# State-space block, windowed attention and gated attention over 16 sequences

A Trainium2 kernel in raw Bass, and a series of changes to it. Each change is traced through the code, then its result is given.

The kernel keeps the residual stream `X` and its normalised copy `Z` in SBUF and passes 16 sequences through a state-space block, then through attention stages. Each engine runs its own queue of named steps from `M_ORDER`, `F_ORDER` or `P_ORDER`, and a step in stage n of the matching `_STAGES` list works on sequence k - n in window k, counted on through both layers in `run_layers`. Every engine has one semaphore for each stage that holds steps of its own, which counts finished steps, starts with a credit of two sequences and is waited on through `at(i, step)`. In the state-space block PE broadcasts B and C rows, VectorE scans, Pool multiplies by C into `m_hc`, and PE sums the eight groups into `bank[1]`. One-time constants are counted on `const_set`: 12 Pool memsets, then one step on ScalarE and three on VectorE.

## The inputs

The reference program's inputs, by name, type and shape:

~~~text
L0_attn_a_resid: float32 [16, 256, 128]
L0_attn_a_norm_w: float32 [128]
L0_attn_a_skip_w: float32 [256, 128]
L0_attn_a_in_w: float32 [256, 128]
L0_attn_a_conv_w: float32 [256, 1, 4]
L0_attn_a_conv_b: float32 [256]
L0_attn_a_wd1: float32 [64, 256]
L0_attn_a_wd2: float32 [256, 64]
L0_attn_a_wd2_b: float32 [256]
L0_attn_a_wb: float32 [16, 256]
L0_attn_a_wc: float32 [16, 256]
L0_attn_a_A_log: float32 [256, 16]
L0_attn_a_W_D: float32 [256]
L0_attn_a_out_w: float32 [128, 256]
L0_attn_b_W: float32 [400, 128]
L0_ffn_wqkv: float32 [2, 128, 1536]
L0_ffn_q_scale: float32 [2, 64]
L0_ffn_k_scale: float32 [2, 64]
L0_ffn_wo: float32 [2, 512, 128]
L0_ffn_ln_g: float32 [2, 128]
L0_ffn_ln_b: float32 [2, 128]
L0_ffn_w1: float32 [2, 128, 682]
L0_ffn_b1: float32 [2, 682]
L0_ffn_w2: float32 [2, 341, 128]
L0_ffn_b2: float32 [2, 128]
~~~

## The kernel

This version passes the check below. Parts that the changes do not touch are left out, as marked.

~~~python
from contextlib import ExitStack
import concourse.bass as bass
from concourse import mybir
P = 128
F32 = mybir.dt.float32
BF16 = mybir.dt.bfloat16
ALU = mybir.AluOpType
ACT = mybir.ActivationFunctionType
AX = mybir.AxisListType
NSEQ, L, D = 16, 256, 128
T = L // P
E, NS, DD, CONV = 256, 16, 64, 4
EC = E // P
GN = 2
NG = NS // GN
H, DH, W = 8, 64, 64
INNER = H * DH
HID = int(D * 4 * 2 / 3)
HC = (HID + P - 1) // P
HR = [min(P, HID - c * P) for c in range(HC)]
PH, PS = 16, 8
PG = PH // 4
LN_EPS = 1e-5
AHEAD = 2
LN_PARTS = 2
LN_PART = NSEQ // LN_PARTS
CALLS = 2
class Stream:
    def __init__(self, sem, steps):
        self.sem, self.steps = sem, steps
        self.index = {s: n for n, s in enumerate(steps)}
        assert len(self.index) == len(steps)
        self.at = 0
        self.credit = AHEAD * len(steps)
    def __call__(self, i, step):
        return (i + (AHEAD - 1)) * len(self.steps) + (self.index[step] + 1)
    def all(self, i):
        return (i + AHEAD) * len(self.steps)
    def done(self, step):
        assert self.steps[self.at % len(self.steps)] == step, (self.steps[self.at % len(self.steps)], step)
        self.at += 1
        return self.sem, 1
class Stages:
    def __init__(self, new_sem, name, order, stages):
        self.order = order.split()
        self.stage = {s: n for n, st in enumerate(stages) for s in st.split()}
        self.streams = [Stream(new_sem(f"{name}_{n}"), mine) if mine else None for n, mine in
                        enumerate([[s for s in self.order if self.stage[s] == n] for n in range(len(stages))])]
    def at(self, i, step):
        stream = self.streams[self.stage[step]]
        return stream.sem, stream(i, step)
    def done(self, step):
        return self.streams[self.stage[step]].done(step)
def run_windows(eng, stages, step, count):
    n = 1 + max(stages.stage.values())
    def window(k, parity, live):
        for s in stages.order:
            lag = stages.stage[s]
            if lag in live:
                step(s, k - lag, (parity - lag) % 2)
    odd = (count - n + 1) % 2
    for k in range(1, n + odd):
        window(k, k % 2, range(min(k, n)))
    with eng.Fori(0, (count - n + 1) // 2) as p:
        for b in range(2):
            window(2 * p + (n + odd + b), (n + odd + b) % 2, range(n))
    for k in range(count + 1, count + n):
        window(k, k % 2, range(k - count, n))
F_STAGES = [
    "zc xT hT qk0 v0 sq0 ve0 v1 ve1 ss0 cl0 rn0 kn0 qa0 qb0 qs0 qk1 sq1 ss1 cl1 rn1 kn1 qa1 qb1 qs1 T00 "
    "Te00 T01 Te01 T10 Te10 T11 Te11",
    "s00 nm00 p00 pT000 pe000 o00 rs00 on00 s01 nm01 p01 pT010 pe010 o01 rs01 on01 s10 nm10 p10 pT100 "
    "pe100 pT101 pe101 o10 rs10 on10 s11 nm11 p11 pT110 pe110 pT111 pe111 o11 rs11 on11",
    "oT0 oe0 oT1 oe1 wo z1 sh hb st mv vv rv zb hn hnT he w1a g0 w1b g1 u1 w1c u0 w2 z2"]
F_ORDER = {
    "dve": "zc hT nm00 z1 ss0 cl0 nm01 rs00 st mv kn0 nm10 qa0 hn on00 ss1 cl1 nm11 pe101 rs01 on01 qs0 kn1 qa1 "
        "u1 rs10 on10 pe111 qs1 u0 rs11 on11 z2",
    "pe": "oT0 xT s00 oT1 qk0 wo pT000 v0 s01 sh o00 v1 s10 pT010 qk1 pT100 s11 pT101 hnT o01 w1a pT110 o10 w1b "
        "pT111 T00 w1c T01 o11 T10 w2 T11",
    "act": "oe0 oe1 p00 sq0 ve0 pe000 hb p01 pe010 p10 sq1 ve1 pe100 he p11 g0 pe110 g1 Te00 Te01 Te10 Te11",
    "pool": "rn0 vv rv qb0 rn1 qb1 zb"}
P_STAGES = [
    "zc xT xTe g abs min exp ln lg cum hg hi r1 mid mid2 lo hgT he v vc q0 qc0 q1 qc1 k0 kc0 k1 kc1",
    "bc00 e00 s00 ab00 u00 m00 rm00 p00 pT00 pe00 o00 bc01 e01 s01 ab01 u01 m01 rm01 p01 pT01 pe01 o01 "
    "bc02 e02 s02 ab02 u02 m02 rm02 p02 pT02 pe02 o02 bc03 e03 s03 ab03 u03 m03 rm03 p03 pT03 pe03 o03 "
    "bc10 e10 s10 ab10 u10 m10 rm10 p10 pT10 pe10 o10 bc11 e11 s11 ab11 u11 m11 rm11 p11 pT11 pe11 o11 "
    "bc12 e12 s12 ab12 u12 m12 rm12 p12 pT12 pe12 o12 bc13 e13 s13 ab13 u13 m13 rm13 p13 pT13 pe13 o13 "
    "ot0",
    "ot1 OT0 rn0 y0 OT1 rn1 y1 x"]
P_ORDER = {
    "dve": "ot1 zc u00 m00 rn0 rm00 y0 u01 m01 rn1 y1 u02 m02 rm01 pe00 min u03 rm02 pe01 m03 lg cum rm03 hg hi "
        "u10 pe02 m10 he rm10 u11 vc r1 pe03 m11 rm11 u12 m12 ot0 pe10 u13 rm12 pe11 m13 mid mid2 rm13 pe12 kc0 pe13 "
        "lo kc1",
    "pe": "bc00 s00 OT0 bc01 s01 OT1 bc02 s02 xT bc03 g s03 bc10 pT00 s10 o00 pT01 s11 o01 pT02 hgT bc11 s12 pT03 v "
        "bc12 s13 o02 o03 pT10 bc13 q0 pT11 o10 q1 pT12 o11 k0 pT13 o12 k1 o13",
    "act": "e00 ab00 e01 ab01 e02 xTe p00 ab02 abs e03 ab03 p01 exp ln ab10 p02 e10 ab11 p03 e11 ab12 e12 p10 "
        "ab13 p11 e13 qc0 p12 qc1 p13",
    "pool": "x"}
M_STAGES = [
    "sq me rr xr xT xTe xe xs skip gate u bc ue hi r1 mid2 z abs exp ln dx",
    "bB0 bC0 a0 c0 bx0 h0 hc0 y0 bB1 bC1 a1 c1 bx1 h1 hc1 y1 bB2 bC2 a2 c2 bx2 h2 hc2 y2 bB3 bC3 a3 c3 bx3 h3 "
    "hc3 y3 bB4 bC4 a4 c4 bx4 h4 hc4 y4 bB5 bC5 a5 c5 bx5 h5 hc5 y5 bB6 bC6 a6 c6 bx6 h6 hc6 bB7 bC7 a7 c7 bx7 "
    "h7 hc7 mid lo delta xx",
    "ys yg out x y6 y7"]
M_ORDER = {
    "dve": "delta lo bx0 h0 bx1 xr h1 ys bx2 h2 yg bx3 h3 x bx4 h4 bx5 h5 ue bx6 h6 r1 bx7 h7",
    "pe": "bB0 bC0 y6 bB1 y7 xT bC1 bB2 bB3 xe bC2 out bC3 bB4 skip bB5 y0 bC4 bB6 u bc y1 bB7 bC5 y2 bC6 z y3 y4 "
        "bC7 y5",
    "act": "mid a0 a1 sq a2 c0 xTe c1 a3 a4 c2 xs c3 a5 gate c4 a6 hi c5 c6 abs a7 exp ln c7 mid2",
    "pool": "me rr hc0 hc1 xx hc2 hc3 hc4 hc5 hc6 dx hc7"}
def run_layers(eng, stages, step, count):
    n = 1 + max(stages.stage.values())
    assert n == 3 and count % 2 == 0
    def window(k, parity, live, layer_of):
        for s in stages.order:
            lag = stages.stage[s]
            if lag in live:
                layer = layer_of(lag)
                step(s, layer, k - lag - layer * count, (parity - lag) % 2)
    for k in (1, 2):
        window(k, k % 2, range(k), lambda lag: 0)
    for layer in range(2):
        with eng.Fori(0, (count - 2) // 2) as p:
            for b in (1, 0):
                window(2 * p + (layer * count + 4 - b), b, range(n), lambda lag: layer)
        if layer == 0:
            for k in (count + 1, count + 2):
                window(k, k % 2, range(n), lambda lag: int(k - lag > count))
    for k in (2 * count + 1, 2 * count + 2):
        window(k, k % 2, range(k - 2 * count, n), lambda lag: 1)
def build(nc, ins, out):
    with ExitStack() as ctx:
        def sb(name, shape, dt=F32):
            return ctx.enter_context(nc.sbuf_tensor(name, shape, dt))
        m_ctx = ExitStack()
        def m_sb(name, shape, dt=F32):
            return m_ctx.enter_context(nc.sbuf_tensor(name, shape, dt))
        def sem(name):
            return ctx.enter_context(nc.semaphore(name))
        bank = [ctx.enter_context(nc.psum_tensor(f"bank{n}", [P, 512], F32)) for n in range(2)]
        pair = [ctx.enter_context(nc.psum_tensor(f"pair{n}", [P, 1024], F32)) for n in range(3)]
        X = sb("X", [P, NSEQ, L])
        Z = sb("Z", [P, NSEQ, L])
# ... lines 144 to 197 left out
        p_g3 = sb("p_g3", [96, 2, L], BF16)
        m_taps = m_sb("m_taps", [P, CONV, E])
        consts += [(m_taps[:], "m_taps")]
        m_inc = m_sb("m_inc", [P, CONV, E])
        m_xT = m_sb("m_xT", [P, CONV - 1 + L])
        m_sq = m_sb("m_sq", [P, T, P])
        m_ss = m_sb("m_ss", [P, T])
        m_rr = m_sb("m_rr", [P, T])
        m_xr = m_sb("m_xr", [P, T, P])
        m_xs = m_sb("m_xs", [P, 2, EC, L])
        m_gate = m_sb("m_gate", [P, 2, EC, L])
        m_u = m_sb("m_u", [DD + 1, L])
        m_r = m_sb("m_r", [96, L])
        m_mid = m_sb("m_mid", [96, L], BF16)
        m_bc = m_sb("m_bc", [96, 2, L], BF16)
        m_t = m_sb("m_t", [P, 3, EC, L])
        m_delta = m_sb("m_delta", [P, 2, EC, L])
        m_dx = m_sb("m_dx", [P, 2, EC, L])
        m_xx = m_sb("m_xx", [P, 2, L])
        m_h = m_sb("m_h", [P, 2, GN, EC, L])
        m_c = m_sb("m_c", [P, 2, GN, L])
        m_hc = m_sb("m_hc", [P, 4, GN, EC, L])
        m_y = m_sb("m_y", [P, EC, L])
        m_yg = m_sb("m_yg", [P, EC, L])
        m_ctx.close()
        f_zc = m_sb("f_zc", [P, L])
        f_z1 = m_sb("f_z1", [P, L])
        f_sq = m_sb("f_sq", [P, 2 * INNER])
        f_ss = m_sb("f_ss", [P, 2 * H])
        f_cs = m_sb("f_cs", [P, 2 * H])
        f_rn = m_sb("f_rn", [P, 2 * H])
        f_kn = m_sb("f_kn", [P, 2, 2 * H, DH])
        f_qa = m_sb("f_qa", [P, 2, 2 * H, DH])
        f_qb = m_sb("f_qb", [P, 2, 2 * H, DH])
# ... lines 232 to 266 left out
        p_y = sb("p_y", [P, T, PH, PS])
        pe_p, act_p, dve_p, pool_p = (Stages(sem, "p_" + e, P_ORDER[e], P_STAGES) for e in ("pe", "act", "dve", "pool"))
        def credit(eng, *streams):
            for s in streams:
                for t in s.streams if isinstance(s, Stages) else [s]:
                    if t:
                        eng.sem_inc(t.sem, t.credit)
        def half(t, k):
            return t[:, 512 * k:512 * k + 512]
        m_x_ps = half(pair[0], 0).rearrange("p (c l) -> p c l", c=EC)
        m_xT_ps = bank[0][:, 0:L]
        m_u_ps = bank[0][0:DD, 0:L]
        m_bc_ps = bank[0][64:96, L:2 * L]
        m_y_ps = bank[1][:].rearrange("p (c l) -> p c l", c=EC)
        m_bx_ps = pair[2][:].rearrange("p (n c l) -> p n c l", n=GN, c=EC)
        def m_bcast(g, k):
            return (half(pair[0], 1) if k else half(pair[1], g % 2)).rearrange("p (n l) -> p n l", n=GN)
        def seq(t, i):
            return t[:, i - 1, :]
        def tiles(ap):
            return ap.rearrange("p (t d) -> p t d", t=T)
        def m_before(stages, i, step, g, back):
            return stages.at(i if g >= back else i - 1, f"{step}{(g - back) % NG}")
        M_LAST = NG - 1
        def m_pe(pe, s, i, b):
            k, g = s.rstrip("0123456789"), int("0" + s[len(s.rstrip("0123456789")):])
            if s == "xT":
                pe.wait_ge(*dve_m.at(i, "xr"))
                pe.wait_ge(*dve_m.at(i - 1, "lo"))
                for t in range(T):
                    mm = nc.tensor.transpose(m_xT_ps[:, t * P:t * P + P], m_xr[:, t, :], ident[:])
            elif s == "xe":
                pe.wait_ge(*act_m.at(i, "xTe"))
                pe.wait_ge(const_set, 15)
                pe.wait_ge(*dve_m.at(i - 1, "delta"))
                for c in range(EC):
                    for j in range(CONV):
                        mm = nc.tensor.matmul(m_x_ps[:, c, :], m_inc[:, j, c * P:c * P + P], m_xT[:, j:j + L],
                                              start=j == 0, stop=j == CONV - 1)
            elif s == "skip":
                pe.wait_ge(*act_m.at(i, "xs"))
                for c in range(EC):
                    mm = nc.tensor.matmul(m_x_ps[:, c, :], mw["skip_w"][:, c * P:c * P + P], m_xT[:, CONV - 1:],
                                          start=True, stop=True)
            elif s == "u" or s == "bc":
                pe.wait_ge(*act_m.at(i, "xs"))
                o, w = (m_u_ps, mw["wd1"]) if s == "u" else (m_bc_ps, mw["wbc"])
                for c in range(EC):
                    mm = nc.tensor.matmul(o, w[:, c, :], m_xs[:, b, c, :], start=c == 0, stop=c == EC - 1)
            elif s == "z":
                pe.wait_ge(const_set, 16)
                pe.wait_ge(*dve_m.at(i, "ue"))
                pe.wait_ge(*act_m.at(i, "gate"))
                for c in range(EC):
                    mm = nc.tensor.matmul(m_x_ps[:, c, :], mw["wd2"][:, c * P:c * P + P], m_u[:], start=True, stop=True)
            elif k == "bB" or k == "bC":
                pe.wait_ge(*dve_m.at(i, "lo"))
                pe.wait_ge(*(m_before(dve_m, i, "bx", g, 2) if k == "bB" else m_before(act_m, i, "c", g, 1)))
                c = "BC".index(k[1])
                for n in range(GN):
                    mm = nc.tensor.matmul(m_bcast(g, c)[:, n, :], sel[:, c * NS + g * GN + n, :], m_bc[:, b, :],
                                          start=True, stop=True)
            elif k == "y":
                pe.wait_ge(*pool_m.at(i, f"hc{g}"))
                if g == 0:
                    pe.wait_ge(*dve_m.at(i - 1, "x"))
                for n in range(GN):
                    mm = nc.tensor.matmul(bank[1][:], ident[:], m_hc[:, g % 4, n].rearrange("p c l -> p (c l)"),
                                          start=g == 0 and n == 0, stop=g == NG - 1 and n == GN - 1)
            elif s == "out":
                pe.wait_ge(*dve_m.at(i, "yg"))
                for t in range(T):
                    for c in range(EC):
                        mm = nc.tensor.matmul(bank[1][:, t * P:t * P + P], m_yg[:, c, t * P:t * P + P],
                                              mw["out_w"][:, c, :], start=c == 0, stop=c == EC - 1)
            mm.then_inc(*pe_m.done(s))
        def m_act(act, s, i, b, z_at):
            k, g = s.rstrip("0123456789"), int("0" + s[len(s.rstrip("0123456789")):])
            if s == "sq":
                act.wait_ge(*pool_m.at(i - 1, "me"))
                for t in range(T):
                    op = nc.scalar.activation(m_sq[:, t, :], tiles(seq(Z, z_at))[:, t, :], ACT.Square,
                                              accum_out=m_ss[:, t:t + 1])
            elif s == "xTe":
                act.wait_ge(*pe_m.at(i, "xT"))
                act.wait_ge(*pe_m.at(i - 1, "skip"))
                op = nc.scalar.activation(m_xT[:, CONV - 1:], m_xT_ps, ACT.Copy, scale=mw["norm_w"][:])
            elif s == "gate":
                act.wait_ge(*pe_m.at(i, "skip"))
                act.wait_ge(*dve_m.at(i - 2, "yg"))
                op = nc.scalar.activation(m_gate[:, b], m_x_ps, ACT.Silu)
                nc.scalar.preload_act_table_set("natural_log_exp_and_others")
            elif s == "xs":
                act.wait_ge(*pe_m.at(i, "xe"))
                act.wait_ge(*dve_m.at(i - 2, "ys"))
                for c in range(EC):
                    op = nc.scalar.activation(m_xs[:, b, c, :], m_x_ps[:, c, :], ACT.Silu, bias=mw["conv_b"][:, c:c + 1])
            elif s == "hi":
                act.wait_ge(*pe_m.at(i, "bc"))
                act.wait_ge(*pe_m.at(i - 2, f"bB{M_LAST}"))
                act.wait_ge(*pe_m.at(i - 2, f"bC{M_LAST}"))
                op = nc.scalar.activation(m_bc[64:96, b], m_bc_ps, ACT.Copy)
            elif s == "mid2":
                act.wait_ge(*dve_m.at(i, "r1"))
                op = nc.scalar.activation(m_bc[32:64, b], m_r[64:96], ACT.Copy)
            elif s == "mid":
                act.wait_ge(*dve_m.at(i - 1, "lo"))
                op = nc.scalar.activation(m_mid[64:96], m_r[64:96], ACT.Copy)
            elif s == "abs":
                act.wait_ge(*pe_m.at(i, "z"))
                op = nc.scalar.activation(m_t[:, 0], m_x_ps, ACT.Abs)
            elif s == "exp":
                act.wait_ge(*act_m.at(i, "abs"))
                op = nc.scalar.activation(m_t[:, 1], m_t[:, 0], ACT.Exp, scale=-1.0)
            elif s == "ln":
                act.wait_ge(*act_m.at(i, "exp"))
                act.wait_ge(*dve_m.at(i - 1, "delta"))
                op = nc.scalar.activation(m_t[:, 2], m_t[:, 1], ACT.Ln, bias=ones[:, 0:1])
            elif k == "a":
                act.wait_ge(const_set, 14)
                act.wait_ge(*dve_m.at(i, "delta"))
                act.wait_ge(*m_before(dve_m, i, "h", g, 2))
                for n in range(GN):
                    for c in range(EC):
                        op = nc.scalar.activation(m_a[:, g % 2, n, c, 1:L], m_delta[:, b, c, 1:L], ACT.Exp,
                                                  scale=m_A[:, c, g * GN + n:g * GN + n + 1])
            elif k == "c":
                act.wait_ge(*pe_m.at(i, f"bC{g}"))
                act.wait_ge(*m_before(pool_m, i, "hc", g, 2))
                op = nc.scalar.activation(m_c[:, g % 2], m_bcast(g, 1), ACT.Copy)
            op.then_inc(*act_m.done(s))
        def m_dve(dve, s, i, b, z_at):
            k, g = s.rstrip("0123456789"), int("0" + s[len(s.rstrip("0123456789")):])
            if s == "xr":
                dve.wait_ge(*pool_m.at(i, "rr"))
                dve.wait_ge(*pe_m.at(i - 1, "xT"))
                for t in range(T):
                    op = nc.vector.tensor_scalar(m_xr[:, t, :], tiles(seq(Z, z_at))[:, t, :], m_rr[:, t:t + 1],
                                                 float(D) ** 0.5, ALU.mult, ALU.mult)
            elif s == "ue":
                dve.wait_ge(*pe_m.at(i, "u"))
                dve.wait_ge(*pe_m.at(i - 1, "z"))
                op = nc.vector.tensor_copy(m_u[0:DD], m_u_ps)
            elif s == "r1":
                dve.wait_ge(*act_m.at(i, "hi"))
                dve.wait_ge(*act_m.at(i - 1, "mid"))
                op = nc.vector.tensor_tensor(m_r[64:96], m_bc_ps, m_bc[64:96, b], ALU.subtract)
            elif s == "lo":
                dve.wait_ge(*act_m.at(i, "mid2"))
                dve.wait_ge(*act_m.at(i, "mid"))
                op = nc.vector.tensor_tensor(m_bc[0:32, b], m_r[64:96], m_mid[64:96], ALU.subtract)
            elif s == "delta":
                dve.wait_ge(*act_m.at(i, "ln"))
                dve.wait_ge(*act_m.at(i - 2, f"a{M_LAST}"))
                op = nc.vector.scalar_tensor_tensor(out=m_delta[:, b], in0=m_x_ps, scalar=0.0, in1=m_t[:, 2],
                                                    op0=ALU.max, op1=ALU.add)
            elif k == "bx":
                dve.wait_ge(*pe_m.at(i, f"bB{g}"))
                dve.wait_ge(*pool_m.at(i, "dx"))
                dve.wait_ge(*m_before(dve_m, i, "h", g, 1))
                op = nc.vector.tensor_tensor(m_bx_ps, m_dx[:, b].unsqueeze(1).broadcast_to([P, GN, EC, L]),
                                             m_bcast(g, 0).unsqueeze(2).broadcast_to([P, GN, EC, L]), ALU.mult)
            elif k == "h":
                dve.wait_ge(*dve_m.at(i, f"bx{g}"))
                dve.wait_ge(*act_m.at(i, f"a{g}"))
                dve.wait_ge(*m_before(pool_m, i, "hc", g, 2))
                flat = "p n c l -> p (n c l)"
                op = nc.vector.tensor_tensor_scan(m_h[:, g % 2].rearrange(flat), m_a[:, g % 2].rearrange(flat),
                                                  pair[2][:], 0.0, ALU.mult, ALU.add)
            elif s == "ys":
                dve.wait_ge(*pe_m.at(i, f"y{M_LAST}"))
                for c in range(EC):
                    op = nc.vector.scalar_tensor_tensor(out=m_y[:, c, :], in0=m_xs[:, b, c, :], scalar=mw["W_D"][:, c:c + 1],
                                                        in1=m_y_ps[:, c, :], op0=ALU.mult, op1=ALU.add)
            elif s == "yg":
                dve.wait_ge(*dve_m.at(i, "ys"))
                dve.wait_ge(*pe_m.at(i - 1, "out"))
                op = nc.vector.tensor_tensor(m_yg[:], m_y[:], m_gate[:, b], ALU.mult)
            elif s == "x":
                dve.wait_ge(*pe_m.at(i, "out"))
                dve.wait_ge(*pool_m.at(i, "xx"))
                op = nc.vector.tensor_tensor(seq(X, z_at), m_xx[:, b], bank[1][:, 0:L], ALU.add)
            op.then_inc(*dve_m.done(s))
        def m_pool(pool, s, i, b, z_at):
            k, g = s.rstrip("0123456789"), int("0" + s[len(s.rstrip("0123456789")):])
            if s == "me":
                pool.wait_ge(*act_m.at(i, "sq"))
                pool.wait_ge(*dve_m.at(i - 1, "xr"))
                op = nc.gpsimd.tensor_tensor(m_rr[:], m_ss[:], eps_sum[:], ALU.add)
            elif s == "rr":
                pool.wait_ge(*pool_m.at(i, "me"))
                op = nc.gpsimd.tensor_tensor(m_rr[:], m_rr[:], mhalf[:, 0:T], ALU.pow)
            elif s == "xx":
                pool.wait_ge(*dve_m.at(i - 2, "x"))
                op = nc.gpsimd.tensor_tensor(m_xx[:, b], seq(X, z_at), seq(Z, z_at), ALU.add)
            elif s == "dx":
                pool.wait_ge(*dve_m.at(i, "delta"))
                pool.wait_ge(*dve_m.at(i - 2, f"bx{M_LAST}"))
                op = nc.gpsimd.tensor_tensor(m_dx[:, b], m_delta[:, b], m_xs[:, b], ALU.mult)
            elif k == "hc":
                pool.wait_ge(*dve_m.at(i, f"h{g}"))
                pool.wait_ge(*act_m.at(i, f"c{g}"))
                pool.wait_ge(*m_before(pe_m, i, "y", g, 4))
                for n in range(GN):
                    op = nc.gpsimd.tensor_tensor(m_hc[:, g % 4, n], m_h[:, g % 2, n],
                                                 m_c[:, g % 2, n].unsqueeze(1).broadcast_to([P, EC, L]), ALU.mult)
            op.then_inc(*pool_m.done(s))
        def ln_dve(dve, k, ready):
            dve.wait_ge(*ready)
            for i in range(NSEQ):
                for t in range(T):
                    op = nc.vector.bn_stats(lst[:, i, t, :], tiles(X[:, i, :])[:, t, :])
                op.then_inc(ln_stats, 1)
            for half_ in range(LN_PARTS):
                dve.wait_ge(ln_stats, k * NSEQ + (half_ + 1) * LN_PART)
                for i in range(half_ * LN_PART, (half_ + 1) * LN_PART):
                    for t in range(T):
                        op = nc.vector.bn_aggr(lmv[:, i, t, :], lst[:, i, t, :])
                op.then_inc(ln_moments, 1)
            for half_ in range(LN_PARTS):
                q = slice(half_ * LN_PART, (half_ + 1) * LN_PART)
                x, z = (v[:, q, :].rearrange("p i (t d) -> p (i t) d", t=T) for v in (X, Z))
                wide = [P, LN_PART * T, D]
                dve.wait_ge(ln_moments, k * LN_PARTS + half_ + 1)
                nc.vector.tensor_tensor(z, x, lmv[:, q, :, 0].rearrange("p i t -> p (i t)").unsqueeze(2)
                                        .broadcast_to(wide), ALU.subtract).then_inc(ln_centred, 1)
                dve.wait_ge(ln_centred, k * LN_PARTS + half_ + 1)
                dve.wait_ge(ln_rstd, k * LN_PARTS + half_ + 1)
                nc.vector.tensor_tensor(z, z, lrs[:, q, :].rearrange("p i t -> p (i t)").unsqueeze(2)
                                        .broadcast_to(wide), ALU.mult).then_inc(ln_z, LN_PART)
        def ln_pool(pool, k):
            for half_ in range(LN_PARTS):
                q = slice(half_ * LN_PART, (half_ + 1) * LN_PART)
                pool.wait_ge(ln_moments, k * LN_PARTS + half_ + 1)
                nc.gpsimd.tensor_tensor(lve[:, q, :], lmv[:, q, :, 1], eps[:].rearrange("p (i t) -> p i t", t=T),
                                        ALU.add).then_inc(ln_var, 1)
                pool.wait_ge(ln_var, k * LN_PARTS + half_ + 1)
                nc.gpsimd.tensor_tensor(lrs[:, q, :].rearrange("p i t -> p (i t)"),
                                        lve[:, q, :].rearrange("p i t -> p (i t)"),
                                        mhalf[:, 0:LN_PART * T], ALU.pow).then_inc(ln_rstd, 1)
        QK = pair[0][:].rearrange("p (x h d) -> p (x h) d", x=2, h=H)
        SC = pair[1][:].rearrange("p (j k) -> p j k", j=4)
        PT_PS = half(pair[2], 0)
        O_PS = half(pair[2], 1)
        KEYS = [(0, P), (P - W, L)]
        def slot(h):
            return (h % 2) * 2 + (h // 2) % 2
        def part_before(t, g):
            return (f"{t}{g - 1}" if g else f"{t - 1}1", 0) if (t, g) != (0, 0) else ("11", 1)
# ... lines 516 to 619 left out
        def f_act(act, s, i, b):
# ... lines 621 to 631 left out
            elif k == "Te":
# ... lines 633 to 635 left out
                T_PS = bank[0][:].rearrange("p (c k) -> p c k", c=4)
# ... lines 637 to 686 left out
        def f_dve(dve, s, i, b, z_at, n):
# ... lines 688 to 690 left out
            if s == "zc":
                dve.wait_ge(*pe_f.at(i - 1, "xT"))
                op = nc.vector.tensor_scalar(f_zc[:], seq(Z, z_at), 1.0, None, ALU.mult)
            elif s == "hT":
                dve.wait_ge(*pe_f.at(i, "xT"))
                dve.wait_ge(*pe_f.at(i - 1, "qk1"))
                dve.wait_ge(*pe_f.at(i - 1, "v1"))
                nc.vector.tensor_copy(f_hT[0:64, :], bank[0][0:64, 0:L])
                op = nc.vector.tensor_copy(f_hT[64:128, 1:L], bank[0][64:128, 0:L - 1])
            elif k == "ss":
                t, = a
                dve.wait_ge(*act_f.at(i, f"sq{t}"))
                op = nc.vector.tensor_reduce(f_ss[:], f_sq[:].rearrange("p (h d) -> p h d", h=2 * H), AX.X, ALU.add)
            elif k == "cl":
# ... lines 705 to 809 left out
        def p_head(g, j):
            return 4 * g + j
        def p_place(g, j):
            return 2 * (g // 2) + j % 2, 2 * (g % 2) + j // 2
        OT_PS = bank[1][:].rearrange("p (g q) -> p g q", g=PG)
        O_HEADS = bank[0][:].rearrange("p (h d) -> p h d", h=PH)
        def p_before(stages, i, step, t, g, back):
            n = PG * t + g - back
            return stages.at(i if n >= 0 else i - 1, f"{step}{n % (T * PG) // PG}{n % PG}")
        P_LAST = f"{T - 1}{PG - 1}"
        def p_pe(pe, s, i, b):
            k, a = s.rstrip("0123456789"), [int(x) for x in s[len(s.rstrip("0123456789")):]]
            if s == "xT":
                pe.wait_ge(*dve_p.at(i, "zc"))
                pe.wait_ge(*dve_p.at(i - 1, "kc1"))
                pe.wait_ge(*dve_p.at(i - 2, "y1"))
                for t in range(T):
                    mm = nc.tensor.transpose(bank[0][:, t * P:t * P + P], p_zc[:, t * P:t * P + P], ident[:])
            elif s == "g":
                pe.wait_ge(*act_p.at(i, "xTe"))
                mm = nc.tensor.matmul(bank[0][0:PH, 0:L], pw["wg"][:], p_xT[:], start=True, stop=True)
            elif s == "hgT":
# ... lines 832 to 847 left out
            elif k == "bc":
                t, g = a
                n = P * (t + 1)
                pe.wait_ge(*dve_p.at(i, "lo"))
                pe.wait_ge(*p_before(act_p, i, "e", t, g, 1))
                for j in range(4):
# ... lines 854 to 883 left out
            elif k == "OT":
                t, = a
                pe.wait_ge(*dve_p.at(i, "ot1"))
                pe.wait_ge(*(dve_p.at(i, "y0") if t else dve_p.at(i, "ot0")))
                for g in range(PG):
                    mm = nc.tensor.transpose(bank[0][:, g * P:g * P + P], p_oT[:, t, g, :], ident[:])
            mm.then_inc(*pe_p.done(s))
        def p_act(act, s, i, b):
            k, a = s.rstrip("0123456789"), [int(x) for x in s[len(s.rstrip("0123456789")):]]
            if s == "xTe":
                act.wait_ge(*pe_p.at(i, "xT"))
                act.wait_ge(*pe_p.at(i - 1, "v"))
                act.wait_ge(*pe_p.at(i - 1, "k1"))
# ... lines 897 to 900 left out
            elif s == "exp":
                act.wait_ge(*act_p.at(i, "abs"))
                op = nc.scalar.activation(p_t[:, 1], p_t[:, 0], ACT.Exp, scale=-1.0)
            elif s == "ln":
                act.wait_ge(*act_p.at(i, "exp"))
                act.wait_ge(*dve_p.at(i - 1, "lg"))
                op = nc.scalar.activation(p_t[:, 2], p_t[:, 1], ACT.Ln, bias=ones[0:PH, 0:1])
# ... lines 908 to 915 left out
            elif k == "e":
                t, g = a
                n = P * (t + 1)
                act.wait_ge(*pe_p.at(i, f"bc{t}{g}"))
                act.wait_ge(*dve_p.at(i, "he"))
                act.wait_ge(*p_before(dve_p, i, "u", t, g, 2))
# ... lines 922 to 941 left out
        def p_dve(dve, s, i, b, z_at):
            k, a = s.rstrip("0123456789"), [int(x) for x in s[len(s.rstrip("0123456789")):]]
            if s == "zc":
                dve.wait_ge(ln_z, 3 * NSEQ)
                dve.wait_ge(*pe_p.at(i - 1, "xT"))
                op = nc.vector.tensor_scalar(p_zc[:], seq(Z, z_at), 1.0, None, ALU.mult)
            elif s == "min":
                dve.wait_ge(*act_p.at(i, "abs"))
                dve.wait_ge(*dve_p.at(i - 1, "hg"))
                op = nc.vector.tensor_scalar(p_t[:, 3], bank[0][0:PH, 0:L], 0.0, None, ALU.min)
            elif s == "lg":
                dve.wait_ge(*act_p.at(i, "ln"))
                dve.wait_ge(*dve_p.at(i, "min"))
                op = nc.vector.tensor_tensor(p_t[:, 4], p_t[:, 3], p_t[:, 2], ALU.subtract)
# ... lines 956 to 962 left out
            elif s == "hi":
                dve.wait_ge(*dve_p.at(i, "hg"))
                dve.wait_ge(*pe_p.at(i - 2, "bc" + P_LAST))
                op = nc.vector.tensor_copy(p_g3[0:PH, b], p_hg[:])
            elif s == "r1":
                dve.wait_ge(*dve_p.at(i, "hi"))
                op = nc.vector.tensor_tensor(p_t[:, 4], p_hg[:], p_g3[0:PH, b], ALU.subtract)
            elif s == "mid":
                dve.wait_ge(*dve_p.at(i, "r1"))
                op = nc.vector.tensor_copy(p_mid[:], p_t[:, 4])
            elif s == "mid2":
                dve.wait_ge(*dve_p.at(i, "r1"))
                op = nc.vector.tensor_copy(p_g3[32:32 + PH, b], p_t[:, 4])
            elif s == "lo":
                dve.wait_ge(*dve_p.at(i, "mid"))
                op = nc.vector.tensor_tensor(p_g3[64:64 + PH, b], p_t[:, 4], p_mid[:], ALU.subtract)
            elif s == "he":
# ... lines 980 to 1032 left out
        def p_pool(pool, s, i, b, x_at):
            pool.wait_ge(*dve_p.at(i, "y1"))
            nc.gpsimd.tensor_tensor(seq(X, x_at), seq(X, x_at), p_y[:].rearrange("p t h d -> p (t h d)"),
                                    ALU.add).then_inc(*pool_p.done(s))
# ... lines 1037 to 1061 left out
        NC = len(consts)
        @block.tensor
        def _(pe):
            credit(pe, pe_m, pe_f, pe_p)
            pe.wait_ge(loaded, 16 * NC)
            run_windows(pe, pe_m, lambda s, i, b: m_pe(pe, s, i, b), NSEQ)
            for call in range(CALLS):
                if call:
                    run_windows(pe, pe_p, lambda s, i, b: p_pe(pe, s, i, b), NSEQ)
                run_layers(pe, pe_f, lambda s, layer, at, b: f_pe(pe, s, (2 * call + layer) * NSEQ + at, b,
                                                                  2 * call + layer + 1), NSEQ)
        @block.scalar
        def _(act):
            credit(act, act_m, act_f, act_p)
            act.wait_ge(loaded, 16 * NC)
            act.wait_ge(const_set, 12)
            nc.scalar.activation(m_A[:], mw["A_log"][:], ACT.Exp).then_inc(const_set, 1)
            act.wait_ge(ln_z, NSEQ)
            run_windows(act, act_m, lambda s, i, b: m_act(act, s, i, b, i), NSEQ)
# ... lines 1081 to 1088 left out
        def _(dve):
            credit(dve, dve_m, dve_f, dve_p)
            ln_dve(dve, 0, (x_loaded, 16 * NSEQ))
            dve.wait_ge(loaded, 16 * NC)
            dve.wait_ge(const_set, 13)
            nc.vector.tensor_scalar(m_A[:], m_A[:], -1.0, None, ALU.mult).then_inc(const_set, 1)
            nc.vector.tensor_tensor(m_inc[:], m_taps[:], mw["in_w"][:].unsqueeze(1).broadcast_to([P, CONV, E]),
                                    ALU.mult).then_inc(const_set, 1)
            nc.vector.memset(m_u[DD:DD + 1, :], 1.0).then_inc(const_set, 1)
            run_windows(dve, dve_m, lambda s, i, b: m_dve(dve, s, i, b, i), NSEQ)
            ln_dve(dve, 1, dve_m.at(NSEQ, "x"))
            for call in range(CALLS):
                if call:
# ... lines 1102 to 1106 left out
                dve.wait_ge(*dve_f.at((call + 1) * 2 * NSEQ, "z2"))
                for half_ in range(LN_PARTS):
                    q = slice(half_ * LN_PART, (half_ + 1) * LN_PART)
                    nc.vector.tensor_tensor(X[:, q, :], X[:, q, :], Z[:, q, :], ALU.add).then_inc(x_done, LN_PART)
                if call == 0:
                    ln_dve(dve, 2, (x_done, NSEQ))
        @block.gpsimd
        def _(pool):
            credit(pool, pool_m, pool_f, pool_p)
            nc.gpsimd.memset(ones[:], 1.0).then_inc(const_set, 1)
            nc.gpsimd.memset(mhalf[:], -0.5).then_inc(const_set, 1)
            nc.gpsimd.memset(m_xT[:, 0:CONV - 1], 0.0).then_inc(const_set, 1)
            nc.gpsimd.memset(m_a[:, :, :, :, 0:1], 0.0).then_inc(const_set, 1)
            nc.gpsimd.memset(f_hT[:, 0:1], 0.0).then_inc(const_set, 1)
            nc.gpsimd.memset(f_v[:, :, :, :, DH:DH + 1].rearrange("p b t h d -> p (b t) h d"), 1.0).then_inc(const_set, 1)
            nc.gpsimd.memset(f_p[:], 0.0).then_inc(const_set, 1)
            nc.gpsimd.memset(p_v[:, :, :, :, 0:PS + 1].rearrange("p b t h d -> p (b t) h d"), 1.0).then_inc(const_set, 1)
            nc.gpsimd.memset(p_v[:, :, :, :, PS + 1:].rearrange("p b t h d -> p (b t) h d"), 0.0).then_inc(const_set, 1)
            nc.gpsimd.memset(p_g3[:], 0.0).then_inc(const_set, 1)
            nc.gpsimd.memset(eps[:], LN_EPS).then_inc(const_set, 1)
            nc.gpsimd.memset(eps_sum[:], LN_EPS * D).then_inc(const_set, 1)
            pool.wait_ge(const_set, 12)
            ln_pool(pool, 0)
            run_windows(pool, pool_m, lambda s, i, b: m_pool(pool, s, i, b, i), NSEQ)
            ln_pool(pool, 1)
            for call in range(CALLS):
                if call:
                    run_windows(pool, pool_p, lambda s, i, b: p_pool(pool, s, i, b, i), NSEQ)
                    ln_pool(pool, 3)
                pool.wait_ge(*(pool_p.at(NSEQ, "x") if call else dve_m.at(NSEQ, "x")))
                for b in range(2):
                    nc.gpsimd.memset(f_qT[:, b], 0.0).then_inc(zeroed, 1)
                run_layers(pool, pool_f, lambda s, layer, at, b: f_pool(pool, s, (2 * call + layer) * NSEQ + at, b), NSEQ)
                if call == 0:
                    pool.wait_ge(*dve_f.at(2 * NSEQ, "z2"))
                    for b in range(2):
                        nc.gpsimd.memset(p_qT[:, b], 0.0).then_inc(zeroed, 1)
                    ln_pool(pool, 2)
def shape_constants(np, bf16):
# ... lines 1146 to 1173 left out
    def chunks(w):
        return w.reshape(-1, P, w.shape[-1]).transpose(1, 0, 2)
    def col(v):
        return v.reshape(-1, P).T
# ... lines 1178 to 1213 left out
def kernel(**inputs):
# ... lines 1215 to 1222 left out
    for name, v in arrays.items():
        v = np.ascontiguousarray(v)
        feeds[f"in_{name}"] = v
        ins[name] = nc.dram_tensor(f"in_{name}", v.shape, mb.dt.from_np(v.dtype), kind="ExternalInput").ap()
    out = nc.dram_tensor("out_x", (NSEQ, L, D), F32, kind="ExternalOutput").ap()
# ... lines 1228 to 1231 left out
~~~

## The check

Each version is built for the chip and then run in the instruction-level simulator with its race detector on. The run must end, and the outputs must be finite and agree with the reference within bounds. A version can fail by a data race (a PSUM bank conflict among them), a semaphore race, a deadlock, NaN or inf, wrong values, a read of memory that it has not written, or a refusal by the build. The simulator fills memory that was never written with NaN and refuses most reads of bytes that still belong to an earlier tile.

## Change 1, to the kernel above

~~~diff
--- before.py
+++ after.py
@@ -97,17 +97,15 @@
         "ab13 p11 e13 qc0 p12 qc1 p13",
     "pool": "x"}
 M_STAGES = [
-    "sq me rr xr xT xTe xe xs skip gate u bc ue hi r1 mid2 z abs exp ln dx",
-    "bB0 bC0 a0 c0 bx0 h0 hc0 y0 bB1 bC1 a1 c1 bx1 h1 hc1 y1 bB2 bC2 a2 c2 bx2 h2 hc2 y2 bB3 bC3 a3 c3 bx3 h3 "
-    "hc3 y3 bB4 bC4 a4 c4 bx4 h4 hc4 y4 bB5 bC5 a5 c5 bx5 h5 hc5 y5 bB6 bC6 a6 c6 bx6 h6 hc6 bB7 bC7 a7 c7 bx7 "
-    "h7 hc7 mid lo delta xx",
-    "ys yg out x y6 y7"]
+    "sq me rr xr xT xTe xe xs skip gate u bc ue hi r1 mid2 mid lo z abs exp ln delta xx dx",
+    "bB0 bC0 a0 c0 bx0 h0 hc0 y0 bB1 bC1 a1 c1 bx1 h1 hc1 y1 bB2 bC2 a2 c2 bx2 h2 hc2 y2 bB3 bC3 a3 c3 bx3 h3 hc3 y3 "
+    "bB4 bC4 a4 c4 bx4 h4 hc4 y4 bB5 bC5 a5 c5 bx5 h5 hc5 y5 bB6 bC6 a6 c6 bx6 h6 hc6 y6 bB7 bC7 a7 c7 bx7 h7 hc7 y7",
+    "ys yg out x"]
 M_ORDER = {
-    "dve": "delta lo bx0 h0 bx1 xr h1 ys bx2 h2 yg bx3 h3 x bx4 h4 bx5 h5 ue bx6 h6 r1 bx7 h7",
-    "pe": "bB0 bC0 y6 bB1 y7 xT bC1 bB2 bB3 xe bC2 out bC3 bB4 skip bB5 y0 bC4 bB6 u bc y1 bB7 bC5 y2 bC6 z y3 y4 "
-        "bC7 y5",
-    "act": "mid a0 a1 sq a2 c0 xTe c1 a3 a4 c2 xs c3 a5 gate c4 a6 hi c5 c6 abs a7 exp ln c7 mid2",
-    "pool": "me rr hc0 hc1 xx hc2 hc3 hc4 hc5 hc6 dx hc7"}
+    "dve": "ys bx0 xr h0 bx1 yg h1 bx2 x h2 bx3 h3 bx4 h4 bx5 ue h5 bx6 h6 r1 bx7 h7 lo delta",
+    "pe": "bB0 bC0 bB1 xT bC1 bB2 xe bC2 bB3 out y0 skip bC3 bB4 u bc bC4 bB5 y1 bC5 bB6 y2 z y3 bC6 bB7 bC7 y4 y5 y6 y7",
+    "act": "sq a0 c0 a1 c1 xTe a2 c2 a3 xs gate c3 a4 c4 hi a5 a6 c5 abs exp c6 mid2 mid a7 ln c7",
+    "pool": "me rr hc0 hc1 hc2 hc3 hc4 hc5 hc6 xx hc7 dx"}
 def run_layers(eng, stages, step, count):
     n = 1 + max(stages.stage.values())
     assert n == 3 and count % 2 == 0
@@ -216,7 +214,7 @@
         m_xx = m_sb("m_xx", [P, 2, L])
         m_h = m_sb("m_h", [P, 2, GN, EC, L])
         m_c = m_sb("m_c", [P, 2, GN, L])
-        m_hc = m_sb("m_hc", [P, 4, GN, EC, L])
+        m_hc = m_sb("m_hc", [P, 2, GN, EC, L])
         m_y = m_sb("m_y", [P, EC, L])
         m_yg = m_sb("m_yg", [P, EC, L])
         m_ctx.close()
@@ -297,7 +295,7 @@
                     mm = nc.tensor.transpose(m_xT_ps[:, t * P:t * P + P], m_xr[:, t, :], ident[:])
             elif s == "xe":
                 pe.wait_ge(*act_m.at(i, "xTe"))
-                pe.wait_ge(const_set, 15)
+                pe.wait_ge(const_set, 16)
                 pe.wait_ge(*dve_m.at(i - 1, "delta"))
                 for c in range(EC):
                     for j in range(CONV):
@@ -314,7 +312,6 @@
                 for c in range(EC):
                     mm = nc.tensor.matmul(o, w[:, c, :], m_xs[:, b, c, :], start=c == 0, stop=c == EC - 1)
             elif s == "z":
-                pe.wait_ge(const_set, 16)
                 pe.wait_ge(*dve_m.at(i, "ue"))
                 pe.wait_ge(*act_m.at(i, "gate"))
                 for c in range(EC):
@@ -331,7 +328,7 @@
                 if g == 0:
                     pe.wait_ge(*dve_m.at(i - 1, "x"))
                 for n in range(GN):
-                    mm = nc.tensor.matmul(bank[1][:], ident[:], m_hc[:, g % 4, n].rearrange("p c l -> p (c l)"),
+                    mm = nc.tensor.matmul(bank[1][:], ident[:], m_hc[:, g % 2, n].rearrange("p c l -> p (c l)"),
                                           start=g == 0 and n == 0, stop=g == NG - 1 and n == GN - 1)
             elif s == "out":
                 pe.wait_ge(*dve_m.at(i, "yg"))
@@ -466,9 +463,9 @@
             elif k == "hc":
                 pool.wait_ge(*dve_m.at(i, f"h{g}"))
                 pool.wait_ge(*act_m.at(i, f"c{g}"))
-                pool.wait_ge(*m_before(pe_m, i, "y", g, 4))
+                pool.wait_ge(*m_before(pe_m, i, "y", g, 2))
                 for n in range(GN):
-                    op = nc.gpsimd.tensor_tensor(m_hc[:, g % 4, n], m_h[:, g % 2, n],
+                    op = nc.gpsimd.tensor_tensor(m_hc[:, g % 2, n], m_h[:, g % 2, n],
                                                  m_c[:, g % 2, n].unsqueeze(1).broadcast_to([P, EC, L]), ALU.mult)
             op.then_inc(*pool_m.done(s))
         def ln_dve(dve, k, ready):
~~~

This re-divides and reorders the steps in `M_STAGES` and `M_ORDER`, cuts `m_hc` from four slots to two, and moves the `const_set` 16 wait from "z" to "xe". Two things are to be checked: whether the new `M_ORDER` queues let every wait be met without a cycle between engines, and whether each `m_hc` slot is rewritten only after the "y" step that reads it has finished.

Pool's order lists "hc0" to "hc7" ascending, and each now waits for the "y" two groups back. PE's "y0" waits for "hc0" and for the previous "x", which stands behind "bx2" and "h1"; of the "hc" steps, "h1" waits only for the previous sequence's "hc7". Before "y1", "bC4" needs "c3", so "hc1". Before "y2", "bC5" needs "c4", so "hc2". Before "y3", "z" needs "ue", behind "h4", so "hc2". Before "y4", "bC7" needs "c6", so "hc4". No "y" needs a product later than its own group's, so the waits close no circle. At the tail "r1" precedes "h7", which frees "mid2 mid a7 ln" and then "lo delta".

Slot `g % 2` was last read by the "y" two groups earlier; for groups 0 and 1 that is "y6" or "y7" of sequence i - 1. `m_before(pe_m, i, "y", g, 2)` names exactly that step. Its increment sits on the second of two matmuls, and matmuls complete in program order, so both reads are over. "z" follows "xe" on PE, so the wait for 16 covers it.

Verdict: it passes the check.

Result: the version passed the check.

## Change 2, on top of change 1

~~~diff
--- before.py
+++ after.py
@@ -295,7 +295,7 @@
                     mm = nc.tensor.transpose(m_xT_ps[:, t * P:t * P + P], m_xr[:, t, :], ident[:])
             elif s == "xe":
                 pe.wait_ge(*act_m.at(i, "xTe"))
-                pe.wait_ge(const_set, 16)
+                pe.wait_ge(const_set, 15)
                 pe.wait_ge(*dve_m.at(i - 1, "delta"))
                 for c in range(EC):
                     for j in range(CONV):
@@ -312,6 +312,7 @@
                 for c in range(EC):
                     mm = nc.tensor.matmul(o, w[:, c, :], m_xs[:, b, c, :], start=c == 0, stop=c == EC - 1)
             elif s == "z":
+                pe.wait_ge(const_set, 16)
                 pe.wait_ge(*dve_m.at(i, "ue"))
                 pe.wait_ge(*act_m.at(i, "gate"))
                 for c in range(EC):
@@ -326,7 +327,7 @@
             elif k == "y":
                 pe.wait_ge(*pool_m.at(i, f"hc{g}"))
                 if g == 0:
-                    pe.wait_ge(*dve_m.at(i - 1, "x"))
+                    pe.wait_ge(*dve_m.at(i - 1, "ys"))
                 for n in range(GN):
                     mm = nc.tensor.matmul(bank[1][:], ident[:], m_hc[:, g % 2, n].rearrange("p c l -> p (c l)"),
                                           start=g == 0 and n == 0, stop=g == NG - 1 and n == GN - 1)
~~~

This lowers the `const_set` wait at "xe" to 15, adds a wait for 16 at "z", and makes "y0" wait for the previous sequence's "ys" instead of its "x". Two things are to be checked: whether the previous "x" has read `bank[1]` before "y0" overwrites it, and whether `const_set` 15 and 16 cover the writes of `m_inc` and the `m_u` ones row.

PE's order holds "out y0", and both steps write `bank[1]`. "out" of sequence i - 1 leaves its result in columns 0 to 255; "y0" of sequence i, with `start=g == 0 and n == 0`, overwrites all 512. VectorE's "x" of i - 1 reads `bank[1][:, 0:L]` after waiting for "out". "y0" waits for "ys" and "hc0", and "hc0" needs "h0" and "c0". VectorE's order is "ys bx0 xr h0 bx1 yg h1 bx2 x", so "ys", "h0" and the "yg" that "out" needs all come before "x".

Once "out" ends, "x" and "y0" may therefore run together, first in window 3 with sequences 1 and 2. The Trainium skill's "PSUM — Partial Sum Buffer" makes a PE write and a VectorE read of one bank and quadrant a collision. The sum can also be overwritten before "x" adds it.

`const_set` counts 12 Pool memsets, ScalarE's 13th, then VectorE's `m_A`, `m_inc` and `m_u` as 14, 15 and 16 in FIFO order. Thus 15 covers `m_inc` at "xe", and 16 covers the row at "z".

Verdict: it fails with a data race.

Result: the version failed with a data race.

~~~text
PsumBankConflict: PSUM bank conflict (core 0): DVE READ(bank1) and the earlier PE WRITE(bank1) both use PSUM bank 1, partitions 0-31, and nothing orders them: the earlier instruction is PE instruction #114 and engine DVE is only synchronized with PE instructions through #112. Two engines may not access one 2048-byte PSUM bank within the same 32-partition quadrant at the same time, reads included and whether or not their bytes overlap (here partitions 0-127 on PE and 0-127 on DVE): the bank is one single-ported RAM per partition and the hardware does not arbitrate. On trn2 the NEFF runs to completion and NRT reports TRAINIUM_NC_ERROR_TYPE_PSUM_COLLISION (NRT_EXEC_COMPLETED_WITH_ERR, code 1004), a colliding read can return corrupted data and a colliding Activation or DVE write is mostly dropped; measured for every pairing of a PE write, an Activation read or write and a DVE read or write in one block, clean across quadrants and across banks. Order the two with a semaphore wait, or put them on different banks. (neuron-cc's scheduler fences such pairs, in a pass concourse does not run; Tile serializes the accesses to each PSUM bank.)
[cut]
~~~

## Change 3, to the kernel above

~~~diff
--- before.py
+++ after.py
@@ -466,9 +466,9 @@
             elif k == "hc":
                 pool.wait_ge(*dve_m.at(i, f"h{g}"))
                 pool.wait_ge(*act_m.at(i, f"c{g}"))
-                pool.wait_ge(*m_before(pe_m, i, "y", g, 4))
+                pool.wait_ge(*m_before(pe_m, i, "y", g, 2))
                 for n in range(GN):
-                    op = nc.gpsimd.tensor_tensor(m_hc[:, g % 4, n], m_h[:, g % 2, n],
+                    op = nc.gpsimd.tensor_tensor(m_hc[:, g % 2, n], m_h[:, g % 2, n],
                                                  m_c[:, g % 2, n].unsqueeze(1).broadcast_to([P, EC, L]), ALU.mult)
             op.then_inc(*pool_m.done(s))
         def ln_dve(dve, k, ready):
~~~

This makes "hc" write `m_hc` at slot `g % 2` and wait for the "y" step two groups back instead of four, leaving the allocation and "y" as they are. Two things are to be checked: whether "y" reads for each `g` the `m_hc` slot that "hc" wrote for that `g`, and whether `M_ORDER` lets "hc" meet its new wait without a cycle.

`m_hc` has four slots. "hc" now writes `m_hc[:, g % 2, n]`, so groups 0 to 7 land in slots 0 and 1 only. "y" still reads `m_hc[:, g % 4, n]`. "y0" and "y1" meet their products in slots 0 and 1. "hc2" then puts its product in slot 0, while "y2" waits for "hc2" and reads slot 2, and "y3" reads slot 3. In window 2, for sequence 1, "y2" is the first read of slot 2, and "hc" has put nothing there. The read is of memory never written, and the product of group 2 is missing from the sum.

The new wait itself can be met. "hc2" waits for "y0", which follows "bC3", "skip" and "bB5" on PE and waits for the previous "x". The furthest of these, "x", stands behind "h3", which needs "hc1". Later, "bC4" before "y1" needs "c3" and so "hc1"; "bC5" before "y2" needs "c4" and so "hc2"; "z" before "y3" needs "ue", behind "h5", and so "hc3". Each lies ahead of the waiting "hc" on Pool, so there is no circle.

Verdict: it reads memory that it has not written, or goes out of bounds.

Result: the version read memory that it had not written, or went out of bounds.

~~~text
RuntimeError: Attempt to read data for sbuf tensor m_hc (id: 74) accessed memory that's uninitialized
~~~

## Change 4, on top of change 1

~~~diff
--- before.py
+++ after.py
@@ -205,8 +205,8 @@
         m_xs = m_sb("m_xs", [P, 2, EC, L])
         m_gate = m_sb("m_gate", [P, 2, EC, L])
         m_u = m_sb("m_u", [DD + 1, L])
-        m_r = m_sb("m_r", [96, L])
-        m_mid = m_sb("m_mid", [96, L], BF16)
+        m_r = m_sb("m_r", [32, L])
+        m_mid = m_sb("m_mid", [32, L], BF16)
         m_bc = m_sb("m_bc", [96, 2, L], BF16)
         m_t = m_sb("m_t", [P, 3, EC, L])
         m_delta = m_sb("m_delta", [P, 2, EC, L])
@@ -274,7 +274,7 @@
         m_x_ps = half(pair[0], 0).rearrange("p (c l) -> p c l", c=EC)
         m_xT_ps = bank[0][:, 0:L]
         m_u_ps = bank[0][0:DD, 0:L]
-        m_bc_ps = bank[0][64:96, L:2 * L]
+        m_bc_ps = bank[0][0:2 * NS, L:2 * L]
         m_y_ps = bank[1][:].rearrange("p (c l) -> p c l", c=EC)
         m_bx_ps = pair[2][:].rearrange("p (n c l) -> p n c l", n=GN, c=EC)
         def m_bcast(g, k):
@@ -295,7 +295,7 @@
                     mm = nc.tensor.transpose(m_xT_ps[:, t * P:t * P + P], m_xr[:, t, :], ident[:])
             elif s == "xe":
                 pe.wait_ge(*act_m.at(i, "xTe"))
-                pe.wait_ge(const_set, 16)
+                pe.wait_ge(const_set, 15)
                 pe.wait_ge(*dve_m.at(i - 1, "delta"))
                 for c in range(EC):
                     for j in range(CONV):
@@ -312,6 +312,7 @@
                 for c in range(EC):
                     mm = nc.tensor.matmul(o, w[:, c, :], m_xs[:, b, c, :], start=c == 0, stop=c == EC - 1)
             elif s == "z":
+                pe.wait_ge(const_set, 16)
                 pe.wait_ge(*dve_m.at(i, "ue"))
                 pe.wait_ge(*act_m.at(i, "gate"))
                 for c in range(EC):
@@ -362,13 +363,13 @@
                 act.wait_ge(*pe_m.at(i, "bc"))
                 act.wait_ge(*pe_m.at(i - 2, f"bB{M_LAST}"))
                 act.wait_ge(*pe_m.at(i - 2, f"bC{M_LAST}"))
-                op = nc.scalar.activation(m_bc[64:96, b], m_bc_ps, ACT.Copy)
+                op = nc.scalar.activation(m_bc[0:32, b], m_bc_ps, ACT.Copy)
             elif s == "mid2":
                 act.wait_ge(*dve_m.at(i, "r1"))
-                op = nc.scalar.activation(m_bc[32:64, b], m_r[64:96], ACT.Copy)
+                op = nc.scalar.activation(m_bc[32:64, b], m_r[:], ACT.Copy)
             elif s == "mid":
                 act.wait_ge(*dve_m.at(i - 1, "lo"))
-                op = nc.scalar.activation(m_mid[64:96], m_r[64:96], ACT.Copy)
+                op = nc.scalar.activation(m_mid[:], m_r[:], ACT.Copy)
             elif s == "abs":
                 act.wait_ge(*pe_m.at(i, "z"))
                 op = nc.scalar.activation(m_t[:, 0], m_x_ps, ACT.Abs)
@@ -407,11 +408,11 @@
             elif s == "r1":
                 dve.wait_ge(*act_m.at(i, "hi"))
                 dve.wait_ge(*act_m.at(i - 1, "mid"))
-                op = nc.vector.tensor_tensor(m_r[64:96], m_bc_ps, m_bc[64:96, b], ALU.subtract)
+                op = nc.vector.tensor_tensor(m_r[:], m_bc_ps, m_bc[0:32, b], ALU.subtract)
             elif s == "lo":
                 dve.wait_ge(*act_m.at(i, "mid2"))
                 dve.wait_ge(*act_m.at(i, "mid"))
-                op = nc.vector.tensor_tensor(m_bc[0:32, b], m_r[64:96], m_mid[64:96], ALU.subtract)
+                op = nc.vector.tensor_tensor(m_bc[64:96, b], m_r[:], m_mid[:], ALU.subtract)
             elif s == "delta":
                 dve.wait_ge(*act_m.at(i, "ln"))
                 dve.wait_ge(*act_m.at(i - 2, f"a{M_LAST}"))
~~~

This moves `m_bc_ps`, `m_r` and `m_mid` to partitions 0 to 31, swaps the high and low parts in `m_bc`, and splits the `const_set` wait between "xe" and "z". Two things are to be checked: whether accesses to `m_u_ps` and `m_bc_ps` in `bank[0]` stay ordered wherever they conflict, and whether `sel` yields the same sum with the parts of `m_bc` swapped.

`m_u_ps` is `bank[0][0:DD, 0:L]`: partitions 0 to 63, columns 0 to 255. `m_bc_ps` becomes partitions 0 to 31, columns 256 to 511 of the same 2 KiB bank, so both use quadrant 0. PE issues "u bc" back to back, and "bc" waits only for "xs", which "u" has already seen. VectorE's "ue" waits for "u" and for the previous "z". When "u" completes, "ue" may read `m_u_ps` while the two "bc" matmuls write quadrant 0.

The Trainium skill's "PSUM — Partial Sum Buffer" says two engines collide there even on disjoint columns. Sequence 1 already meets it. ScalarE's "hi" reads `m_bc_ps` with no order against "ue" either, a second collision; it comes later because "hi" waits for "bc".

"bB" and "bC" contract all 96 rows of `m_bc[:, b, :]` with `sel`. Rows r, 32 + r and 64 + r hold three parts of one value, which the version it starts from must recover as their sum, so `sel`, built in lines left out, has to weigh them alike. Swapping the first and last block keeps the same three terms, so this place holds.

Verdict: it fails with a data race.

Result: the version failed with a data race.

~~~text
PsumBankConflict: PSUM bank conflict (core 0): DVE READ(bank0) and the earlier PE WRITE(bank0) both use PSUM bank 0, partitions 0-31, and nothing orders them: the earlier instruction is PE instruction #16 and engine DVE is only synchronized with PE instructions through #14. Two engines may not access one 2048-byte PSUM bank within the same 32-partition quadrant at the same time, reads included and whether or not their bytes overlap (here partitions 0-31 on PE and 0-63 on DVE): the bank is one single-ported RAM per partition and the hardware does not arbitrate. On trn2 the NEFF runs to completion and NRT reports TRAINIUM_NC_ERROR_TYPE_PSUM_COLLISION (NRT_EXEC_COMPLETED_WITH_ERR, code 1004), a colliding read can return corrupted data and a colliding Activation or DVE write is mostly dropped; measured for every pairing of a PE write, an Activation read or write and a DVE read or write in one block, clean across quadrants and across banks. Order the two with a semaphore wait, or put them on different banks. (neuron-cc's scheduler fences such pairs, in a pass concourse does not run; Tile serializes the accesses to each PSUM bank.)
[cut]
~~~

## Change 5, on top of change 1

~~~diff
--- before.py
+++ after.py
@@ -214,7 +214,7 @@
         m_xx = m_sb("m_xx", [P, 2, L])
         m_h = m_sb("m_h", [P, 2, GN, EC, L])
         m_c = m_sb("m_c", [P, 2, GN, L])
-        m_hc = m_sb("m_hc", [P, 2, GN, EC, L])
+        m_hc = m_sb("m_hc", [P, 4, GN, EC, L])
         m_y = m_sb("m_y", [P, EC, L])
         m_yg = m_sb("m_yg", [P, EC, L])
         m_ctx.close()
@@ -295,7 +295,7 @@
                     mm = nc.tensor.transpose(m_xT_ps[:, t * P:t * P + P], m_xr[:, t, :], ident[:])
             elif s == "xe":
                 pe.wait_ge(*act_m.at(i, "xTe"))
-                pe.wait_ge(const_set, 16)
+                pe.wait_ge(const_set, 15)
                 pe.wait_ge(*dve_m.at(i - 1, "delta"))
                 for c in range(EC):
                     for j in range(CONV):
@@ -312,6 +312,7 @@
                 for c in range(EC):
                     mm = nc.tensor.matmul(o, w[:, c, :], m_xs[:, b, c, :], start=c == 0, stop=c == EC - 1)
             elif s == "z":
+                pe.wait_ge(const_set, 16)
                 pe.wait_ge(*dve_m.at(i, "ue"))
                 pe.wait_ge(*act_m.at(i, "gate"))
                 for c in range(EC):
@@ -328,7 +329,7 @@
                 if g == 0:
                     pe.wait_ge(*dve_m.at(i - 1, "x"))
                 for n in range(GN):
-                    mm = nc.tensor.matmul(bank[1][:], ident[:], m_hc[:, g % 2, n].rearrange("p c l -> p (c l)"),
+                    mm = nc.tensor.matmul(bank[1][:], ident[:], m_hc[:, g % 4, n].rearrange("p c l -> p (c l)"),
                                           start=g == 0 and n == 0, stop=g == NG - 1 and n == GN - 1)
             elif s == "out":
                 pe.wait_ge(*dve_m.at(i, "yg"))
@@ -463,9 +464,9 @@
             elif k == "hc":
                 pool.wait_ge(*dve_m.at(i, f"h{g}"))
                 pool.wait_ge(*act_m.at(i, f"c{g}"))
-                pool.wait_ge(*m_before(pe_m, i, "y", g, 2))
+                pool.wait_ge(*m_before(pe_m, i, "y", g, 4))
                 for n in range(GN):
-                    op = nc.gpsimd.tensor_tensor(m_hc[:, g % 2, n], m_h[:, g % 2, n],
+                    op = nc.gpsimd.tensor_tensor(m_hc[:, g % 4, n], m_h[:, g % 2, n],
                                                  m_c[:, g % 2, n].unsqueeze(1).broadcast_to([P, EC, L]), ALU.mult)
             op.then_inc(*pool_m.done(s))
         def ln_dve(dve, k, ready):
~~~

This gives `m_hc` four slots, indexes it by `g % 4` in "hc" and "y", makes "hc" wait four groups back, and splits the `const_set` wait between "xe" and "z". Two things are to be checked: whether each `m_hc` slot is rewritten only after its "y" has read it, and whether `const_set` 15 at "xe" and 16 at "z" cover `m_inc` and the `m_u` ones row.

"hc" and "y" both index `m_hc` by `g % 4`, so slot 0 serves groups 0 and 4, slot 1 groups 1 and 5, and so on. "hc4" waits through `m_before(pe_m, i, "y", g, 4)` for "y0"; "hc0" waits for "y4" of sequence i - 1. In each case that step is the slot's previous reader. Its increment is on the second of two matmuls, which complete in program order, so both halves have been read. For groups 0 to 3 of sequence 1 the wait names sequence 0: at most 48 on a stream of 24 steps, met by the credit of 48. In PE's order the "y" four groups back precedes the one two back, so no wait lengthens and no circle can form. Four slots of 4 KiB take 16 KiB per partition, as in the kernel above.

Twelve Pool memsets and ScalarE's `m_A` bring `const_set` to 13. VectorE, which waits for 13, then adds `m_A`, `m_inc` and the `m_u` row in FIFO order as 14, 15 and 16. "xe" reads `m_inc` after 15, and "z" reads `m_u[:]` after 16, so both are covered.

Verdict: it passes the check.

Result: the version passed the check.

## Change 6, to the kernel above

~~~diff
--- before.py
+++ after.py
@@ -329,9 +329,9 @@
             elif k == "y":
                 pe.wait_ge(*pool_m.at(i, f"hc{g}"))
                 if g == 0:
-                    pe.wait_ge(*dve_m.at(i - 1, "x"))
+                    pe.wait_ge(*dve_m.at(i - 1, "ys"))
                 for n in range(GN):
-                    mm = nc.tensor.matmul(bank[1][:], ident[:], m_hc[:, g % 4, n].rearrange("p c l -> p (c l)"),
+                    mm = nc.tensor.matmul(bank[1][:], ident[:], m_hc[:, g % 2, n].rearrange("p c l -> p (c l)"),
                                           start=g == 0 and n == 0, stop=g == NG - 1 and n == GN - 1)
             elif s == "out":
                 pe.wait_ge(*dve_m.at(i, "yg"))
~~~

This makes "y0" wait for the previous sequence's "ys" instead of its "x", and makes "y" read `m_hc` at slot `g % 2` instead of `g % 4`. Two things are to be checked: whether "y" reads for each `g` the `m_hc` slot that "hc" wrote for that `g`, and whether the previous "x" has read `bank[1]` before "y0" overwrites it.

"hc" writes `m_hc[:, g % 4, n]`, and "y" now reads `m_hc[:, g % 2, n]`. "hc2" fills slot 2, but "y2" waits for "hc2" and reads slot 0, where "hc0" wrote. The next writer of slot 0 is "hc4", whose `m_before(pe_m, i, "y", g, 4)` names "y0". "hc4" also waits for "h4" and "c4", which reach PE's "bB4" and "bC4". In PE's order "y0 bC4 bB6 u bc y1 bB7 bC5 y2" all of these stand before "y2". Nothing holds "hc4" until "y2" has read, so Pool may overwrite slot 0 under that read: a data race. Even without the overlap, "y2" would add the wrong group.

The other wait is a second fault. "y0" follows "bB5", which needs "bx3", and VectorE runs "yg bx3 h3 x". "ys" and "h0" also precede "x", so "y0" can overwrite `bank[1]` before the previous "x" reads it. "x" is in stage 2 and first runs in window 3; "hc4" and "y2" of sequence 1 already clash in window 2.

Verdict: it fails with a data race.

Result: the version failed with a data race.

~~~text
RaceCondition: Single-core race (core 0)
WRITE(m_hc) without proper synchronization with prior op READ(m_hc) which is PE instruction #67, but this WRITE is only synchronized with PE instructions through #54.
Prior Instruction I-290 :  PE Matmult wait:S[m_pool_1]>=22 out=[dt.float32@bank1_set:[[512, 128], [1, 512]]] in=[dt.float32@m_hc_set:[[4096, 128], [1, 512]], dt.float32@ident_set:[[128, 128], [1, 128]]] start_tensor_calc=False stop_tensor_calc=False tile_size=(128, 128) tile_position=(0, 0) 
Current Instruction I-14144 :  PL TensorTensor wait:S[m_pe_1]>=55 out=[dt.float32@m_hc_set:[[4096, 128], [1, 512]]] in=[dt.float32@m_h_set:[[2048, 128], [1, 512]], dt.float32@m_c_set:[[1024, 128], [0, 2], [1, 256]]] op=AluOpType.mult 
~~~
